# A change to a kernel

A Trainium2 kernel in raw Bass. Each change is traced through the code before it is run; then its result is given, and at the end why.

## The inputs

From the reference program:

~~~python
kernel_name = 'mk_seq_preln_d1_jaxref_r4_0fe826'
_drawn_inputs = setup_inputs
def setup_inputs(seed: int=0):
    np.random.seed(seed)
    _w = jnp.asarray
    def _L0_attn_setup():
        import jax, jax.numpy as jnp
        import numpy as np
        N_HEADS = 16
        key = jax.random.key(seed)
        ks = jax.random.split(key, 6)
        B, C, E = (2, 512, 256)
        s = 1.0 / np.sqrt(E)
        return {'x': jax.random.normal(ks[0], (B, C, E), jnp.float32), 'Wq': jax.random.normal(ks[1], (E, E), jnp.float32) * s, 'Wk': jax.random.normal(ks[2], (E, E), jnp.float32) * s, 'Wv': jax.random.normal(ks[3], (E, E), jnp.float32) * s, 'Wo': jax.random.normal(ks[4], (E, E), jnp.float32) * s, 'bo': jnp.zeros((E,), jnp.float32)}
    _L0_attn_in = _L0_attn_setup()
    def _L0_ffn_setup():
        import jax, jax.numpy as jnp
        import numpy as np
        BLOCK_SIZE = 32
        FP6_E2M3_MAX = 7.5
        def _build_fp6_e2m3_grid():
            vals = set()
            for bits in range(64):
                s = bits >> 5 & 1
                e = bits >> 3 & 3
                m = bits & 7
                v = m / 8.0 if e == 0 else (1.0 + m / 8.0) * 2.0 ** (e - 1)
                vals.add(-v if s else v)
            return np.array(sorted(vals), dtype=np.float32)
        _GRID = jnp.asarray(_build_fp6_e2m3_grid())
        def _nearest_on_grid(x, grid):
            idx = jnp.clip(jnp.searchsorted(grid, x), 0, grid.shape[0] - 1)
            idx_lo = jnp.maximum(idx - 1, 0)
            v_hi = grid[idx]
            v_lo = grid[idx_lo]
            return jnp.where(jnp.abs(x - v_lo) <= jnp.abs(x - v_hi), v_lo, v_hi)
        def _mx_quantize(t, eps=1e-30):
            rows, K = t.shape
            blocks = t.reshape(rows, K // BLOCK_SIZE, BLOCK_SIZE)
            scales = jnp.maximum(jnp.max(jnp.abs(blocks), axis=-1) / FP6_E2M3_MAX, eps)
            q = _nearest_on_grid(blocks / scales[..., None], _GRID)
            return (q, scales)
        key = jax.random.key(seed)
        k1, k2, k3 = jax.random.split(key, 3)
        x = jax.random.normal(k1, (8, 2048, 256), dtype=jnp.float32)
        weight = jax.random.normal(k2, (256, 256), dtype=jnp.float32) * 0.02
        bias = jax.random.normal(k3, (256,), dtype=jnp.float32) * 0.02
        return {'x': x, 'weight': weight, 'bias': bias}
    _L0_ffn_in = _L0_ffn_setup()
    _d = {'L0_attn_x': _L0_attn_in['x'], 'L0_attn_Wq': _L0_attn_in['Wq'], 'L0_attn_Wk': _L0_attn_in['Wk'], 'L0_attn_Wv': _L0_attn_in['Wv'], 'L0_attn_Wo': _L0_attn_in['Wo'], 'L0_attn_bo': _L0_attn_in['bo'], 'L0_ffn_weight': _L0_ffn_in['weight'], 'L0_ffn_bias': _L0_ffn_in['bias']}
    _x0 = _d['L0_attn_x']
    _d['L0_attn_x'] = jax.random.normal(jax.random.fold_in(jax.random.key(seed), 1), (4, 2048, 256), dtype=_x0.dtype)
    del _x0
    return _d
def setup_inputs(seed=0):
    import zlib
    import numpy as np
    out = dict(_drawn_inputs(seed))
    spreads = {'L0_attn_bo': (0.0, 0.1)}
    factors = {'L0_ffn_bias': 2.938}
    for name, (base, spread) in spreads.items():
        noise = np.random.default_rng([zlib.crc32(name.encode()), seed]).standard_normal(out[name].shape)
        drawn = base * np.exp(spread * noise) if base else spread * noise
        out[name] = jnp.asarray(drawn.astype(out[name].dtype))
    for name, factor in factors.items():
        out[name] = (out[name] * factor).astype(out[name].dtype)
    return out
~~~

## The kernel

This version passes the check below. Parts that the changes do not touch are left out, as marked.

~~~python
import concourse.bass as bass
from concourse import mybir
from contextlib import ExitStack
F32 = mybir.dt.float32
BF16 = mybir.dt.bfloat16
I32 = mybir.dt.int32
ALU = mybir.AluOpType
ACT = mybir.ActivationFunctionType
AX = mybir.AxisListType
P = 128
B, C, E = 4, 2048, 256
H, D = 16, 16
HG = 4
NG = B * H // HG
CHUNK = 512
NCH = B * C // CHUNK
TILES = CHUNK // P
QC = C // CHUNK
KB = C // P
EH = E // P
LEVELS = 3
ROWS = 6 * D
VW = D + 1
# ... lines 24 to 26 left out
LOWEST = -3e38
# ... lines 28 to 32 left out
QC_ORDER = list(range(QC - 1, 1, -1)) + [0, 1]
def key_blocks(qc):
    diagonal, full = [TILES * qc + j for j in range(TILES)], list(range(TILES * qc))
# ... lines 36 to 39 left out
    return mixed + full
STEPS = [(qc, kb) for qc in QC_ORDER for kb in key_blocks(qc)]
NS = len(STEPS)
STARTS = [s for s in range(NS) if s == 0 or STEPS[s][0] != STEPS[s - 1][0]]
ENDS = [s - 1 for s in STARTS[1:]] + [NS - 1]
DIAGONAL = [s for s, (qc, kb) in enumerate(STEPS) if kb >= TILES * qc]
# ... lines 46 to 68 stand in the diff
    return CHUNK - max(kb - TILES * qc, 0) * P
def piece_width(n4):
    t, c = PIECES[n4 // HG]
# ... lines 72 to 78 stand in the diff
    for s in range(len(room)):
        limit = sum(room[:s + 1]) / sum(room) * sum(cost)
        mine = []
        while n4 < NP * HG and done + cost[n4] / 2 <= limit and room[s]:
            mine.append(n4)
            done += cost[n4]
            n4 += 1
        at.append(mine)
    assert n4 == NP * HG
# ... lines 88 to 94 stand in the diff
def layer_kernel(nc, x, wq, wk, wv, wo, bo, wf, bf, out):
    qk_scratch = nc.dram_tensor("qk_scratch", [2, LEVELS, E, B * C], BF16, kind="Internal").ap()
    v_scratch = nc.dram_tensor("v_scratch", [B, QC, H // HG, P, TILES * HG * VW], F32, kind="Internal").ap()
    ctx_scratch = nc.dram_tensor("ctx_scratch", [B, QC, H // HG, P, TILES * HG * D], F32, kind="Internal").ap()
    x_dram = x.rearrange("b (n j p) e -> (b n) p j e", p=P, j=TILES)
    out_dram = out.rearrange("b (n j p) e -> (b n) p j e", p=P, j=TILES)
    with ExitStack() as stack:
        def sbuf(name, shape, dt=F32):
            return stack.enter_context(nc.sbuf_tensor(name, [P] + shape, dt))
        def sem(name):
            return stack.enter_context(nc.semaphore(name))
        ident = sbuf("ident", [P])
        identb = sbuf("identb", [P], BF16)
        maskb = sbuf("maskb", [P], BF16)
        zerob = sbuf("zerob", [CHUNK], BF16)
        eps = sbuf("eps", [1])
        w_q = sbuf("w_q", [EH, E])
        w_k = sbuf("w_k", [EH, E])
        w_v = sbuf("w_v", [EH, E])
        w_o = sbuf("w_o", [EH, E])
        w_f = sbuf("w_f", [EH, E])
        w_fT = sbuf("w_fT", [EH, E])
        bias_o = sbuf("bias_o", [E])
        bias_f = sbuf("bias_f", [E])
        ones_row = sbuf("ones_row", [P])
        x_in = [sbuf(f"x_in{u}", [TILES, E]) for u in range(2)]
        stats = sbuf("stats", [TILES, 6])
        moments = sbuf("moments", [TILES, 2])
        deviation = sbuf("deviation", [TILES])
        inv_dev = sbuf("inv_dev", [TILES])
        ARENA = 16 * 1024
        arena = sbuf("arena", [ARENA])
        taken = [0]
        def view(n):
            a = taken[0]
            taken[0] += n
            assert taken[0] <= ARENA
            return arena[:, a:a + n]
        xn = [view(TILES * E).rearrange("p (j e) -> p j e", j=TILES) for u in range(2)]
        xnT = [view(EH * CHUNK).rearrange("p (e n) -> p e n", e=EH) for u in range(2)]
        rest = [view(CHUNK) for m in range(4)]
        parts = [[view(LEVELS * CHUNK // 2).bitcast(BF16).rearrange("p (l n) -> p l n", l=LEVELS)
                  for m in range(4)] for u in range(2)]
# ... lines 138 to 153 stand in the diff
        taken[0] = 0
        ctx_in = [view(TILES * E).rearrange("p (j e) -> p j e", j=TILES) for u in range(2)]
        ctxT = view(EH * CHUNK).rearrange("p (e n) -> p e n", e=EH)
        xdT = view(EH * CHUNK).rearrange("p (e n) -> p e n", e=EH)
        x_mid = [view(TILES * E).rearrange("p (j e) -> p j e", j=TILES) for u in range(2)]
# ... lines 159 to 164 left out
        y_out = [probs[u][:, 0:TILES * E // CHUNK, :].rearrange("p a (j e) -> p (a j) e", e=E) for u in range(2)]
        NB = TILES * E // BLOCK
        HALF = TILES * E // 2
        block_max = sbuf("block_max", [NB])
        block_scale = [sbuf(f"block_scale{u}", [NB]) for u in range(2)]
        inv_scale = sbuf("inv_scale", [NB])
        psum = stack.enter_context(nc.psum_tensor("psum", [P, 8, CHUNK], F32))
        bank = [psum[:, i, :] for i in range(8)]
        acc_bank, turn_bank = bank[ACC_BANK], bank[TURN_BANK]
        turned_x, proj_bank, v_bank = psum[:, 0:2, :], bank[2:4], bank[4]
        turned_ctx, turned_xd, attn_pair, ffn_pair = psum[:, 0:2, :], psum[:, 2:4, :], psum[:, 4:6, :], bank[6:8]
# ... lines 176 to 179 left out
        vchain = sem("vchain")
# ... lines 181 to 196 left out
        kq_loaded = [[sem(f"kq_loaded{u}_{c}") for c in range(QC)] for u in range(2)]
        v_loaded = [sem(f"v_loaded{u}") for u in range(2)]
        row_loaded = [sem(f"row_loaded{u}") for u in range(2)]
# ... lines 200 to 202 left out
        piece_used = sem("piece_used")
        neg_ready = sem("neg_ready")
        rows_turned = sem("rows_turned")
        rows_ready = sem("rows_ready")
        scores_ready = sem("scores_ready")
# ... lines 208 to 212 left out
        ctx_ready = sem("ctx_ready")
# ... lines 214 to 223 left out
        dev2_ready = sem("dev2_ready")
# ... lines 225 to 245 left out
        def done(eng, semaphore, value):
            eng.wait_ge(semaphore, value + unit[semaphore.name])
        def wait_alone(eng, semaphore, value):
            eng.wait_ge(semaphore, value)
            eng.sem_inc(waits_passed, 1)
        def done_alone(eng, semaphore, value):
            wait_alone(eng, semaphore, value + unit[semaphore.name])
        def chunk_steps(eng, step, deep, loop_end=NCH):
            first = (deep - 1) + (deep - 1) % 2
# ... lines 255 to 261 left out
        def before_first(g):
            return isinstance(g, int) and g < 0
        def first_use(chunk):
            return isinstance(chunk[1], int) and chunk[1] == 0
        def steps(eng, step, finish):
# ... lines 267 to 272 left out
            half = NG // 2 - 1
            for p in range(TURN_LAG, NS + TURN_LAG):
                step(2 * half, half, 0, p, 1)
            for p in range(TURN_LAG, NS):
                step(2 * half + 1, half, 1, p, 0)
            finish(NG - 1)
        def groups(eng, body):
            with eng.Fori(0, NG // 2 - 1) as i:
                body(i * 2, i, 0, False, False)
                body(i * 2 + 1, i, 1, False, False)
            i = NG // 2 - 1
# ... lines 284 to 286 left out
        def _(sp):
            for semaphore, n in started:
                sp.sem_inc(semaphore, n)
            def load_weights():
                for w_sb, w in ((w_q, wq), (w_k, wk), (w_v, wv), (w_o, wo)):
                    sp.dma_start(w_sb[:, :, :], w.rearrange("(e p) n -> p e n", p=P)).then_inc(weights_loaded, 16)
                sp.dma_start(w_f[:, :, :], wf.rearrange("(e p) n -> p e n", p=P)).then_inc(weights_loaded, 16)
                sp.dma_start(bias_o[0:1, :], bo.rearrange("(a n) -> a n", a=1)).then_inc(weights_loaded, 16)
                sp.dma_start(bias_f[0:1, :], bf.rearrange("(a n) -> a n", a=1)).then_inc(weights_loaded, 16)
            K_STACK = ((0, 3, 0, 1), (3, 2, 0, 1), (5, 1, 0, 1))
            Q_STACK = ((0, 3, 0, 0), (3, 2, 1, 0), (5, 1, 2, 0))
            def load_rows(g, half, u, c):
                batch_tokens = (g // QC) * C + c * CHUNK
                head_row = (g % QC) * HG * D
                for which, rows, stack_ in ((0, q_rows, Q_STACK), (1, k_rows, K_STACK)):
                    for first, count, part, step in stack_:
# ... lines 303 to 311 stand in the diff
                             .rearrange("a c g p n -> (a g p) c n")).then_inc(v_loaded[u], 16)
            def first_rows(k):
                g, c = divmod(k - ROWS_STEP, QC)
                if g == 0 and c == 0:
                    for u in range(2):
                        done_alone(sp, qk_stored[u], 64 * QC // 2)
                        done_alone(sp, v_stored[u], 16 * QC // 2)
                if 0 <= g < 2:
                    load_rows(g, 0, g, QC - 1 - c)
                    if c == QC - 1:
                        load_values(g, g)
            def load_store(new, middle, old):
                if new:
                    n, half, u = new
                    if not first_use(new):
                        wait_alone(sp, xn_ready, n - 1)
                    sp.dma_start(x_in[u][:, :, :], x_dram[bass.ds(n, 1), :, :, :].rearrange("a p j e -> (a p) j e")
                                 ).then_inc(x_loaded[u], 16)
                    if isinstance(n, int) and n == 0:
                        load_weights()
                if old:
                    n, half, u = old
                    for m in range(4):
                        wait_alone(sp, low_ready, n * 4 + m + 1)
                        sp.dma_start(
                            qk_scratch[m // 2, :, (m % 2) * P:(m % 2 + 1) * P, bass.ds(n * CHUNK, CHUNK)]
                            .rearrange("l p n -> p l n"), parts[u][m]).then_inc(qk_stored[u], 16)
                    wait_alone(sp, v_copied, n * 2 + 2)
                    sp.dma_start(
                        v_scratch.rearrange("b c g p n -> (b c) p g n")[bass.ds(n, 1), :, :, :]
                        .rearrange("a p g n -> (a p) g n"),
# ... lines 343 to 359 stand in the diff
                    for v in range(2):
                        done_alone(sp, ctx_stored[v], 16 * NG * QC // 2)
                if not first_use(new):
                    wait_alone(sp, ctx_turned, n - 1)
                for g in range(H // HG):
                    src = ctx_scratch.rearrange("b c g p n -> (b c) g p n")[bass.ds(n, 1), g, :, :]
                    sp.dma_start(ctx_in[u][:, :, g * HG * D:(g + 1) * HG * D],
                                 src.rearrange("a p (j n) -> (a p) j n", j=TILES)).then_inc(ctx_loaded[u], 16)
                if not first_use(new):
                    wait_alone(sp, mid_x_ready, n - 1)
                sp.dma_start(x_in[u][:, :, :], x_dram[bass.ds(n, 1), :, :, :].rearrange("a p j e -> (a p) j e")
                             ).then_inc(x_again[u], 16)
            def feed(g, half, u, last_pair, last):
                def refill(c, step):
                    if not last_pair:
                        wait_alone(sp, scores_ready, (g * NS + step + 1) * HG)
                        load_rows(g + 2, half + 1, u, c)
                def store_ctx(j):
                    done_alone(sp, ctx_ready, g * QC + j + 1)
                    sp.dma_start(
# ... lines 380 to 394 stand in the diff
                    done_alone(sp, values_done, g * NS + NS + 1)
                    load_values(g + 2, u)
                if last:
                    for v in range(2):
                        done_alone(sp, ctx_stored[v], 16 * (NG * QC // 2 - 2))
                        load_c((v, 0, v))
                store_ctx(3)
            groups(sp, feed)
            def load_store_c(new, middle, old, oldest):
                if new and not first_use(new):
                    load_c(new)
                if oldest:
                    n, half, u = oldest
                    done_alone(sp, y_ready, n + 1)
                    sp.dma_start(out_dram[bass.ds(n, 1), :, :, :].rearrange("a p j e -> (a p) j e"), y_out[u]
                                 ).then_inc(y_stored[u], 16)
            chunk_steps(sp, load_store_c, 4)
            for u in range(2):
                done_alone(sp, y_stored[u], 16 * NCH // 2)
        @block.gpsimd
        def _(pool):
# ... lines 416 to 425 left out
            for u in range(2):
                nc.gpsimd.memset(k_rows[u][ROWS:ROWS + LEVELS, :, :], 1.0).then_inc(one_rows_ready, 1)
                pool.wait_ge(one_rows_ready, u + 1)
            def low_parts(new, old):
                if old:
                    n, half, u = old
                    for m in range(4):
                        pool.wait_ge(mid_ready, n * 4 + m + 1)
                        nc.gpsimd.tensor_tensor(out=parts[u][m][:, 2, :], in0=rest[m], in1=parts[u][m][:, 1, :],
                                                op=ALU.subtract).then_inc(low_ready, 1)
            chunk_steps(pool, low_parts, 2)
            def mask(g, half, u, last_pair, last):
                for d, s in enumerate(DIAGONAL):
                    qc, kb = STEPS[s]
                    j = kb - TILES * qc
                    wait_alone(pool, probs_ready, (g * NS + s) * HG + HG)
# ... lines 442 to 448 left out
            def elementwise(new, middle, old):
                if middle:
# ... lines 451 to 457 left out
                    for a in range(2):
# ... lines 459 to 461 left out
                        nc.gpsimd.tensor_tensor(
# ... lines 463 to 465 left out
                            .broadcast_to([P, NB // 2, BLOCK]), op=ALU.mult).then_inc(xd_ready, 1)
            chunk_steps(pool, elementwise, 3)
        @block.scalar
        def _(act):
# ... lines 470 to 517 left out
            def stage_b(g, half, u, p, more):
                group, s, parity = (g, p, u) if p < NS else (g + 1, p - NS, 1 - u)
                kind = parity if more > 1 or (p < NS and more) else LAST_GROUP
                a = CHUNK - step_width(s)
                done(act, values_done, group * NS + s - NPROBS + 2)
                for h in range(HG):
                    n = s * HG + h
                    act.wait_ge(scores_ready, group * NS * HG + n + 1)
                    nc.scalar.activation(probs[s % NPROBS][:, h, a:CHUNK],
                                         bank[ring_bank(SCORE_BANKS, kind, n)][:, a:CHUNK],
                                         ACT.Exp, scale=SCALE).then_inc(probs_ready, 1)
                for j, end in enumerate(ENDS):
                    if p == end + COPY_LAG and not before_first(g):
                        copy_acc(g * QC + j, g * NS + end + 1)
            steps(act, stage_b, lambda g: copy_acc(g * QC + QC - 1, g * NS + NS))
            def stage_c(new, middle, old):
# ... lines 534 to 538 left out
                if old:
                    n, half, u = old
                    act.wait_ge(xd_turned, n + 1)
                    done(act, ffn_ready, n)
# ... lines 543 to 545 left out
                    act.wait_ge(var2_ready, n + 1)
                    nc.scalar.activation(deviation[:, :], moments[:, :, 1], ACT.Sqrt, bias=eps[:, 0:1]
                                         ).then_inc(dev2_ready, 1)
            chunk_steps(act, stage_c, 3)
        @block.vector
        def _(dve):
# ... lines 552 to 558 stand in the diff
            def link(instruction):
                links[0] += 1
                instruction.then_inc(weights_chain, 1)
                dve.wait_ge(weights_chain, links[0])
            def chained(base, per, order):
                count = [0]
                def link_(instruction):
                    count[0] += 1
                    assert count[0] <= per
                    instruction.then_inc(vchain, 1)
                    dve.wait_ge(vchain, base + order * per + count[0])
                return link_
            def quantise(t, lo, hi, amax, scale, inv, blocks, link, link_hi):
                t3 = t.rearrange("p (a b) -> p a b", b=BLOCK)
                link(nc.vector.tensor_reduce(amax, t3, AX.X, ALU.max, apply_absolute_value=True))
                link(nc.vector.tensor_scalar(scale, amax, 1.0 / FP6_MAX, MIN_SCALE, ALU.mult, ALU.max))
                link(nc.vector.reciprocal(inv, scale))
                link(nc.vector.tensor_tensor(out=t3, in0=t3, in1=inv[:, :, None].broadcast_to([P, blocks, BLOCK]),
                                             op=ALU.mult))
                link(nc.vector.tensor_scalar(lo.bitcast(I32), t.bitcast(I32), EXPONENT, None, ALU.bitwise_and))
                link_hi(nc.vector.tensor_scalar(hi, lo, 1.0, ROUND + 0.125, ALU.max, ALU.mult))
                link(nc.vector.tensor_scalar(lo, lo, 1.0, ROUND, ALU.max, ALU.mult))
# ... lines 581 to 586 left out
            def round_weights():
                for total, shift in ((w_even, w_lo), (w_odd, w_hi)):
                    link(nc.vector.tensor_tensor(out=total, in0=wf_flat, in1=shift, op=ALU.add))
                    link(nc.vector.tensor_tensor(out=total, in0=total, in1=shift, op=ALU.subtract))
                link(nc.vector.tensor_tensor(out=w_even, in0=w_even, in1=w_odd, op=ALU.min))
                nc.vector.tensor_tensor(out=wf_flat.rearrange("p (a b) -> p a b", b=BLOCK),
                                        in0=w_even.rearrange("p (a b) -> p a b", b=BLOCK),
                                        in1=block_scale[0][:, 0:WB][:, :, None].broadcast_to([P, WB, BLOCK]),
                                        op=ALU.mult).then_inc(wf_ready, 1)
            def copy_turned_weights():
                dve.wait_ge(wf_turned, 1)
                nc.vector.tensor_copy(w_fT[:, :, :], bank[MAX_BANKS[-1]].rearrange("p (e n) -> p e n", e=EH)
                                      ).then_inc(wfT_ready, 1)
            def take_piece(group, u, n4):
                t, c = PIECES[n4 // HG]
# ... lines 602 to 608 stand in the diff
            def stage_a(new, old):
                def left(m):
                    n, half, u = old
                    dve.wait_ge(high_ready, n * 4 + m + 1)
                    if not (isinstance(n, int) and n == 0):
                        dve.wait_ge(low_ready, n * 4 + m - 3)
                    nc.vector.tensor_tensor(out=rest[m], in0=proj_bank[m % 2], in1=parts[u][m][:, 0, :],
                                            op=ALU.subtract).then_inc(rest_ready, 1)
                if new:
                    n, half, u = new
                    link_ = chained(base_a, PER_A, n)
                    dve.wait_ge(x_loaded[u], half * 16 + 16)
                    for j in range(TILES):
                        ins = nc.vector.bn_stats(stats[:, j, :], x_in[u][:, j, :])
                    link_(ins)
                    dve.sem_inc(waits_passed, 1)
                    for j in range(TILES):
                        ins = nc.vector.bn_aggr(moments[:, j, :], stats[:, j, :])
                    ins.then_inc(var_ready, 1)
                k = new[0] if new else NCH
                pieces = FIRST_PIECES_AT[k] if isinstance(k, int) else []
                def take(slot):
                    for n4 in share(pieces, slot, SLOTS):
                        take_piece(0, 0, n4)
                if isinstance(k, int) and k == PIECES_STEP:
# ... lines 634 to 638 left out
                if new:
                    dve.wait_ge(dev_ready, n + 1)
                    link_(nc.vector.reciprocal(inv_dev[:, :], deviation[:, :]))
                    if not first_use(new):
                        dve.wait_ge(xn_turned, n - 1)
                    for j in range(TILES):
                        ins = nc.vector.tensor_scalar(xn[u][:, j, :], x_in[u][:, j, :], moments[:, j, 0:1],
                                                      inv_dev[:, j:j + 1], ALU.subtract, ALU.mult)
                    ins.then_inc(xn_ready, 1)
# ... lines 648 to 651 left out
                    take(2 + m)
                if isinstance(k, int) and k == WEIGHTS_STEP:
                    scale_weights()
                if isinstance(k, int) and k == WEIGHTS_STEP + 1:
                    round_weights()
# ... lines 657 to 683 stand in the diff
                nc.vector.reciprocal(inv_den[:, :, :], turned[:, :, :, D]).then_inc(den_inverted, 1)
                dve.wait_ge(den_inverted, g * QC + j + 1)
                done(dve, ctx_stored[j % 2], (g * (QC // 2) + j // 2) * 16)
                nc.vector.tensor_tensor(out=ctx_out[j % 2][:, :, :, :], in0=turned[:, :, :, 0:D],
# ... lines 688 to 707 stand in the diff
            def stage_c(new, middle, old):
                if middle:
                    n, half, u = middle
                    link_ = chained(base_c, PER_C, n)
                    def link_hi(instruction):
                        instruction.then_inc(round_ready, 1)
                        dve.wait_ge(round_ready, n + 1)
                    dve.wait_ge(x_again[u], half * 16 + 16)
                    dve.wait_ge(attn_ready, n + 1)
                    if not first_use(middle):
                        done(dve, y_ready, n - 1)
# ... lines 719 to 721 left out
                    for j in range(TILES):
                        ins = nc.vector.bn_stats(stats[:, j, :], x_mid[u][:, j, :])
                    ins.then_inc(mid_x_ready, 1)
                    wait_alone(dve, mid_x_ready, n + 1)
                    for j in range(TILES):
                        ins = nc.vector.bn_aggr(moments[:, j, :], stats[:, j, :])
                    ins.then_inc(var2_ready, 1)
                    dve.wait_ge(dev2_ready, n + 1)
                    link_(nc.vector.reciprocal(inv_dev[:, :], deviation[:, :]))
                    if not first_use(middle):
                        dve.wait_ge(xd_ready, n * 2 - 2)
                    for j in range(TILES):
                        ins = nc.vector.tensor_scalar(xn2[u][:, j * E:(j + 1) * E], x_mid[u][:, j, :],
                                                      moments[:, j, 0:1], inv_dev[:, j:j + 1],
                                                      ALU.subtract, ALU.mult)
                    link_(ins)
                    quantise(xn2[u], lo_round, hi_round[u], block_max[:, :], block_scale[u][:, :],
                             inv_scale[:, :], NB, link_, link_hi)
                    link_(nc.vector.tensor_tensor(out=even_sum[u], in0=xn2[u], in1=lo_round, op=ALU.add))
                    nc.vector.tensor_tensor(out=even_sum[u], in0=even_sum[u], in1=lo_round, op=ALU.subtract
                                            ).then_inc(even_ready, 1)
                if old:
                    n, half, u = old
                    done(dve, ffn_ready, n + 1)
                    done(dve, y_stored[u], half * 16)
# ... lines 747 to 759 left out
        def _(pe):
# ... lines 761 to 763 left out
            def max_piece(group, u, n4, wait_bank=True):
                t, c = PIECES[n4 // HG]
                h = n4 % HG
                diagonal = c == t // TILES
                width = piece_width(n4)
# ... lines 769 to 775 stand in the diff
                    ins = nc.tensor.matmul(dst[:, width - P:width], identb[:, :], maskb[:, :],
                                           start=False, stop=True)
                ins.then_inc(piece_ready, 1)
            def turn_weights():
                pe.wait_ge(wf_ready, 1)
                for o in range(EH):
                    for e in range(EH):
                        ins = nc.tensor.transpose(bank[MAX_BANKS[-1]][:, e * E + o * P:e * E + (o + 1) * P],
                                                  w_f[:, o, e * P:(e + 1) * P], ident[:, :])
                ins.then_inc(wf_turned, 1)
            def stage_a(new, old):
                k = new[0] if new else NCH
                pieces = FIRST_PIECES_AT[k] if isinstance(k, int) else []
                def make(slot):
                    for n4 in share(pieces, slot, SLOTS):
                        if first_of_chunk(n4):
                            pe.wait_ge(kq_loaded[0][PIECES[n4 // HG][1]], KQ_DMAS * 16)
                        if n4 == RING - 1:
                            pe.wait_ge(wfT_ready, 1)
                        max_piece(0, 0, n4, wait_bank=False)
                def project(m):
                    n, half, u = old
                    if not (isinstance(n, int) and n == 0 and m < 2):
                        pe.wait_ge(rest_ready, n * 4 + m - 1)
                    w = (w_q, w_k)[m // 2]
                    for e in range(EH):
                        ins = nc.tensor.matmul(proj_bank[m % 2], w[:, e, (m % 2) * P:(m % 2 + 1) * P],
                                               xnT[u][:, e, :], start=(e == 0), stop=(e == EH - 1))
                    ins.then_inc(proj_ready, 1)
                def project_v(j2):
# ... lines 806 to 808 left out
                    for j in range(2):
                        for e in range(EH):
                            t = 2 * j2 + j
                            ins = nc.tensor.matmul(v_bank[:, j * E:(j + 1) * E],
                                                   xnT[u][:, e, t * P:(t + 1) * P], w_v[:, e, :],
                                                   start=(e == 0), stop=(e == EH - 1))
                    ins.then_inc(v_ready, 1)
                if old:
                    pe.wait_ge(xnT_ready, old[0] + 1)
                    project(0)
                    if isinstance(k, int) and k == PIECES_STEP:
# ... lines 820 to 829 left out
                if new:
                    n, half, u = new
                    pe.wait_ge(xn_ready, n + 1)
                    for e in range(EH):
                        for j in range(TILES):
                            ins = nc.tensor.transpose(turned_x[:, e, j * P:(j + 1) * P],
                                                      xn[u][:, j, e * P:(e + 1) * P], ident[:, :])
                    ins.then_inc(xn_turned, 1)
                if old:
                    project_v(1)
                    make(5)
            chunk_steps(pe, stage_a, 2, ROWS_STEP)
            pe.wait_ge(xnT_ready, NCH)
            pe.wait_ge(rest_ready, 4 * NCH)
# ... lines 844 to 852 stand in the diff
            def head_scores(g, u, s, h, kind):
# ... lines 854 to 864 stand in the diff
                a = max(kb - TILES * qc, 0) * P
                if s in DIAGONAL:
                    pe.wait_ge(probs_masked, g * len(DIAGONAL) + DIAGONAL.index(s) + 1)
                else:
                    pe.wait_ge(probs_ready, (g * NS + s) * HG + HG)
                if s in STARTS:
                    done(pe, acc_copied, g * QC + STARTS.index(s))
                for h in range(HG):
                    ins = nc.tensor.matmul(psum[32 * h:32 * h + VW, ACC_BANK, a:CHUNK],
                                           v_in[u][:, kb, h * VW:(h + 1) * VW], probs[s % NPROBS][:, h, a:CHUNK],
                                           start=(s in STARTS), stop=(s in ENDS))
                ins.then_inc(values_done, 1)
            def turn_acc(cc):
                done(pe, acc_copied, cc + 1)
                done(pe, ctx_ready, cc)
                for j in range(TILES):
# ... lines 881 to 899 stand in the diff
                    elif more:
# ... lines 901 to 915 stand in the diff
                    values(g + 1, 1 - u, p - 1 - NS)
                elif not before_first(g):
                    values(g, u, p - 1)
            def finish(g):
                values(g, g % 2, NS - 1)
                turn_acc(g * QC + QC - 1)
            steps(pe, stage_b, finish)
            pe.wait_ge(probs_ready, HG * NG * NS)
            def linear(banks, xT, w, bias):
                for a in range(2):
                    nc.tensor.matmul(banks[a], ones_row[0:1, :], bias[0:1, None, :].broadcast_to([1, 2, E]),
                                     start=True, stop=False)
                    for j in range(2):
                        for e in range(EH):
                            t = 2 * a + j
                            ins = nc.tensor.matmul(banks[a][:, j * E:(j + 1) * E], xT[:, e, t * P:(t + 1) * P],
                                                   w[:, e, :], start=False, stop=(j == 1 and e == EH - 1))
                return ins
            def stage_c(new, middle, old):
                if new:
                    n, half, u = new
                    pe.wait_ge(ctx_loaded[u], half * 64 + 64)
                    for e in range(EH):
                        for j in range(TILES):
                            ins = nc.tensor.transpose(turned_ctx[:, e, j * P:(j + 1) * P],
                                                      ctx_in[u][:, j, e * P:(e + 1) * P], ident[:, :])
                    ins.then_inc(ctx_turned, 1)
                if old:
                    n, half, u = old
                    done(pe, xdT_ready, n)
                    for a in range(2):
                        pe.wait_ge(xd_ready, n * 2 + a + 1)
                        for e in range(EH):
                            for j in (2 * a, 2 * a + 1):
                                ins = nc.tensor.transpose(turned_xd[:, e, j * P:(j + 1) * P],
                                                          xd[u][:, j, e * P:(e + 1) * P], ident[:, :])
                    ins.then_inc(xd_turned, 1)
# ... lines 953 to 983 left out
~~~

## The check

Each version is built for the chip and then run in the instruction-level simulator with its race detector on. The run must end, and the outputs must be finite and agree with the reference within bounds. A version can fail by a data race, a semaphore race, a deadlock, NaN or inf, wrong values, a read of memory that it has not written, or a refusal by the build. The simulator fills memory that was never written with NaN and refuses most reads of bytes that still belong to an earlier tile. The race detector takes semaphore waits and drains, with what follows from them, as order. Queue order serves between TensorE's matmuls and transposes, except in the row-tile case below; on another engine it does not order a compute instruction's write after an earlier compute instruction's read, whatever the distance. It also counts as data races, when nothing orders them, two engines on one PSUM bank and 32-partition quadrant, reads included; two matmuls from different row tiles of one tiling mode into one bank and quadrant; and two Pool instructions in which different Q7 cores both read or both write the same 16 partitions, the cores being counted from each operand's start partition. A wait on an engine's compute instruction covers its earlier compute instructions. Most reads of SBUF or PSUM bytes last written under another tensor's name are refused, padding included.

## Change 1, to the kernel above

~~~diff
--- before.py
+++ after.py
@@ -46,23 +46,28 @@
 NPROBS = 4
 COPY_LAG = 2
 TURN_LAG = 4
-PIECES = [(t, c) for c in reversed(range(QC)) for t in range(TILES * c, KB)]
+LATE, EARLY = 0, 1
+HALF_TILES = KB // 2
+HALF_OF = [EARLY if t < HALF_TILES else LATE for t in range(KB)]
+PIECES = [(t, c) for part in (LATE, EARLY) for c in reversed(range(QC)) for t in range(TILES * c, KB)
+          if HALF_OF[t] == part]
 NP = len(PIECES)
+NP_LATE = sum(HALF_OF[t] == LATE for t, c in PIECES) * HG
 KQ_DMAS = 12
-MAX_FIRST, MAX_LAST = 0, 35
-MAX_ROWS_STEP = 36
 RING = 3
 SCORE_BANKS, ACC_BANK, TURN_BANK, MAX_BANKS = [0, 1, 2], 3, 4, [5, 6, 7]
 LAST_GROUP = 2
-LAST_BANKS = SCORE_BANKS[1:] + SCORE_BANKS[:1] + MAX_BANKS
+LAST_FIRST = (TURN_LAG + 1) * HG
+LAST_BANKS = SCORE_BANKS + MAX_BANKS
 def ring_bank(banks, kind, n):
-    return LAST_BANKS[n % len(LAST_BANKS)] if kind == LAST_GROUP else banks[(n + kind) % RING]
+    if kind == LAST_GROUP and n >= LAST_FIRST:
+        return LAST_BANKS[(n - LAST_FIRST) % len(LAST_BANKS)]
+    return banks[(n + kind % 2) % RING] if kind != LAST_GROUP else banks[(n + 1) % RING]
 def heads_before(kind, n, heads):
-    size = len(LAST_BANKS) if kind == LAST_GROUP else RING
-    if n >= size:
-        return n - size + 1
-    if kind:
-        return min(n - RING + 1, 0)
+    if kind == LAST_GROUP and n >= LAST_FIRST + len(LAST_BANKS):
+        return n - len(LAST_BANKS) + 1
+    if kind or n >= RING:
+        return n - RING + 1
     return max(m - heads + 1 for m in range(heads) if (m + 1) % RING in range(n + 1))
 def step_width(s):
     qc, kb = STEPS[s]
@@ -72,7 +77,7 @@
     return CHUNK if c < t // TILES else (t % TILES + 1) * P
 def first_of_chunk(n4):
     t, c = PIECES[n4 // HG]
-    return n4 % HG == 0 and t == TILES * c
+    return n4 % HG == 0 and t == max(TILES * c, HALF_TILES)
 def spread_pieces(room):
     cost = [piece_width(n4) + 64 for n4 in range(NP * HG)]
     at, done, n4 = [], 0, 0
@@ -88,7 +93,11 @@
     return at
 def share(pieces, slot, slots):
     return pieces[slot * len(pieces) // slots:(slot + 1) * len(pieces) // slots]
-PIECES_AT = spread_pieces([step_width(s) if MAX_FIRST <= s <= MAX_LAST else 0 for s in range(NS)])
+PIECES_AT = spread_pieces([step_width(p % NS) if p >= TURN_LAG else 0 for p in range(NS + TURN_LAG)])
+LATE_SPLIT = min(p for p in range(NS) if NP_LATE - 1 in PIECES_AT[p])
+LATE_TURN = LATE_SPLIT + 1
+EARLY_SPLIT, EARLY_TURN = TURN_LAG, TURN_LAG + 1
+assert LATE_TURN < NS - 2
 ROWS_STEP, WEIGHTS_STEP, PIECES_STEP = QC + 2, QC + 2, QC + 4
 FIRST_PIECES_AT = spread_pieces([int(k >= PIECES_STEP) for k in range(NCH + 1)])
 SLOTS = 6
@@ -138,16 +147,16 @@
         v_out = [view(H // HG * TILES * HG * VW).rearrange("p (g j h d) -> p g j h d", g=H // HG, j=TILES, h=HG)
                  for u in range(2)]
         k_rows = [sbuf(f"k_rows{u}", [HG, C], BF16) for u in range(2)]
-        q_rows = [sbuf(f"q_rows{u}", [HG, C], BF16) for u in range(2)]
+        q_rows = [sbuf(f"q_rows{u}", [2, HG, C // 2], BF16) for u in range(2)]
         v_in = [sbuf(f"v_in{u}", [KB, HG * VW]) for u in range(2)]
         probs = [sbuf(f"probs{u}", [HG, CHUNK]) for u in range(2)]
         probs += [arena[:, ARENA - k * HG * CHUNK:ARENA - (k - 1) * HG * CHUNK]
                   .rearrange("p (h n) -> p h n", h=HG) for k in (1, 2)]
         acc_sb = sbuf("acc_sb", [CHUNK])
-        max_parts = sbuf("max_parts", [HG, KB, QC])
-        maxima = sbuf("maxima", [HG * KB])
-        neg_rest = sbuf("neg_rest", [HG * KB])
-        neg_max = sbuf("neg_max", [LEVELS, HG * KB], BF16)
+        max_parts = sbuf("max_parts", [2, HG, HALF_TILES, QC])
+        maxima = sbuf("maxima", [2, HG * HALF_TILES])
+        neg_rest = sbuf("neg_rest", [2, HG * HALF_TILES])
+        neg_max = sbuf("neg_max", [LEVELS, 2, HG * HALF_TILES], BF16)
         max_rows = sbuf("max_rows", [2, P], BF16)
         inv_den = sbuf("inv_den", [TILES, HG])
         ctx_out = [sbuf(f"ctx_out{u}", [TILES, HG, D]) for u in range(2)]
@@ -303,9 +312,13 @@
                         for r in range(count):
                             src = qk_scratch[which, part + step * r, bass.ds(head_row, HG * D),
                                              bass.ds(batch_tokens, CHUNK)]
+                            dst = rows[u][(first + r) * D:(first + r + 1) * D]
+                            if which == 0:
+                                dst = dst[:, 1 - c // 2, :, (c % 2) * CHUNK:(c % 2 + 1) * CHUNK]
+                            else:
+                                dst = dst[:, :, c * CHUNK:(c + 1) * CHUNK]
                             sp.dma_start(
-                                rows[u][(first + r) * D:(first + r + 1) * D, :, c * CHUNK:(c + 1) * CHUNK],
-                                src.rearrange("(h r) n -> r h n", h=HG)).then_inc(kq_loaded[u][c], 16)
+                                dst, src.rearrange("(h r) n -> r h n", h=HG)).then_inc(kq_loaded[u][c], 16)
             def load_values(g, u):
                 sp.dma_start(v_in[u][:, :, :].rearrange("p (c j) d -> p c (j d)", c=QC),
                              v_scratch[bass.ds(g // QC, 1), :, bass.ds(g % QC, 1), :, :]
@@ -343,17 +356,18 @@
                         v_out[u].rearrange("p g j h d -> p g (j h d)")).then_inc(v_stored[u], 16)
                 if new and isinstance(new[0], int):
                     first_rows(new[0])
-            def load_max_rows(u):
+            def load_max_rows(u, part):
                 for l in range(LEVELS):
-                    src = max_rows[(l % 2) * 64:(l % 2) * 64 + HG * KB, l // 2, :]
-                    sp.dma_start(q_rows[u][ROWS + l:ROWS + l + 1, :, :].rearrange("o h (t n) -> o (h t) n", n=P),
+                    first = (l % 2) * 2 * HG * HALF_TILES + part * HG * HALF_TILES
+                    src = max_rows[first:first + HG * HALF_TILES, l // 2, :]
+                    sp.dma_start(q_rows[u][ROWS + l:ROWS + l + 1, part, :, :].rearrange("o h (t n) -> o (h t) n", n=P),
                                  src).then_inc(row_loaded[u], 16)
             chunk_steps(sp, load_store, 3, ROWS_STEP)
             for u in range(2):
                 done_alone(sp, qk_stored[u], 64 * NCH // 2)
                 done_alone(sp, v_stored[u], 16 * NCH // 2)
             wait_alone(sp, rows_ready, 1)
-            load_max_rows(0)
+            load_max_rows(0, LATE)
             def load_c(new):
                 n, half, u = new
                 if isinstance(n, int) and n == 2:
@@ -380,15 +394,17 @@
                         ctx_scratch[bass.ds(g // QC, 1), QC_ORDER[j], bass.ds(g % QC, 1), :, :]
                         .rearrange("a g p n -> (a g p) n"),
                         ctx_out[j % 2][:, :, :, :].rearrange("p j h d -> p (j h d)")).then_inc(ctx_stored[j % 2], 16)
+                wait_alone(sp, rows_ready, 2 * g + 2)
+                load_max_rows(u, EARLY)
                 refill(3, ENDS[0])
                 store_ctx(0)
                 refill(2, ENDS[1])
                 store_ctx(1)
+                if not last:
+                    wait_alone(sp, rows_ready, 2 * g + 3)
+                    wait_alone(sp, scores_ready, g * NS * HG + 1)
+                    load_max_rows(1 - u, LATE)
                 store_ctx(2)
-                if not last:
-                    wait_alone(sp, rows_ready, g + 2)
-                    wait_alone(sp, scores_ready, g * NS * HG + 1)
-                    load_max_rows(1 - u)
                 refill(1, ENDS[3])
                 refill(0, ENDS[3])
                 if not last_pair:
@@ -552,7 +568,8 @@
             nc.vector.memset(eps[:, :], EPS)
             for u in range(2):
                 nc.vector.memset(v_out[u][:, :, :, :, D:VW], 1.0)
-            nc.vector.memset(max_parts[:, :, :, :], LOWEST)
+            nc.vector.memset(max_parts[:, :, :, :, :], LOWEST)
+            nc.vector.memset(neg_max[:, :, :, :], 0.0)
             nc.vector.memset(zerob[:, :], 0.0)
             nc.vector.memset(ones_row[0:1, :], 1.0).then_inc(ones_ready, 1)
             links = [0]
@@ -602,7 +619,7 @@
                 h = n4 % HG
                 width = piece_width(n4)
                 dve.wait_ge(piece_ready, group * (NP * HG) + n4 + 1)
-                return nc.vector.tensor_reduce(max_parts[:, h, t, c:c + 1], bank[ring_bank(MAX_BANKS, u, n4)][:, 0:width], AX.X,
+                return nc.vector.tensor_reduce(max_parts[:, HALF_OF[t], h, t % HALF_TILES, c:c + 1], bank[ring_bank(MAX_BANKS, u, n4)][:, 0:width], AX.X,
                                                ALU.max).then_inc(piece_used, 1)
             PER_A = 2
             base_a = 0
@@ -657,27 +674,29 @@
             chunk_steps(dve, stage_a, 2, ROWS_STEP)
             PER_B = 4
             base_b = base_a + PER_A * NCH
-            def split_maxima(group):
-                link_ = chained(base_b, PER_B, group)
-                dve.wait_ge(piece_used, group * (NP * HG) + NP * HG)
-                link_(nc.vector.tensor_reduce(maxima[:, :], max_parts[:, :, :, :].rearrange("p h t c -> p (h t) c"),
+            def split_maxima(group, part):
+                link_ = chained(base_b, PER_B, group * 2 + part)
+                dve.wait_ge(piece_used, group * (NP * HG) + (NP_LATE if part == LATE else NP * HG))
+                link_(nc.vector.tensor_reduce(maxima[:, part, :],
+                                              max_parts[:, part, :, :, :].rearrange("p h t c -> p (h t) c"),
                                               AX.X, ALU.max))
-                dve.wait_ge(rows_turned, group)
-                link_(nc.vector.tensor_scalar(neg_max[:, 0, :], maxima[:, :], -1.0, None, ALU.mult))
-                link_(nc.vector.scalar_tensor_tensor(out=neg_rest[:, :], in0=maxima[:, :], scalar=-1.0,
-                                                     in1=neg_max[:, 0, :], op0=ALU.mult, op1=ALU.subtract))
-                link_(nc.vector.tensor_copy(neg_max[:, 1, :], neg_rest[:, :]))
-                nc.vector.tensor_tensor(out=neg_max[:, 2, :], in0=neg_rest[:, :], in1=neg_max[:, 1, :],
-                                        op=ALU.subtract).then_inc(neg_ready, 1)
-            def copy_rows(group, loaded):
-                dve.wait_ge(rows_turned, group + 1)
+                if not (isinstance(group, int) and group == 0 and part == LATE):
+                    dve.wait_ge(rows_turned, group * 2 + part)
+                link_(nc.vector.tensor_scalar(neg_max[:, 0, part, :], maxima[:, part, :], -1.0, None, ALU.mult))
+                link_(nc.vector.scalar_tensor_tensor(out=neg_rest[:, part, :], in0=maxima[:, part, :], scalar=-1.0,
+                                                     in1=neg_max[:, 0, part, :], op0=ALU.mult, op1=ALU.subtract))
+                link_(nc.vector.tensor_copy(neg_max[:, 1, part, :], neg_rest[:, part, :]))
+                nc.vector.tensor_tensor(out=neg_max[:, 2, part, :], in0=neg_rest[:, part, :],
+                                        in1=neg_max[:, 1, part, :], op=ALU.subtract).then_inc(neg_ready, 1)
+            def copy_rows(group, part, loaded):
+                dve.wait_ge(rows_turned, group * 2 + part + 1)
                 if loaded is not None:
                     dve.wait_ge(*loaded)
                 nc.vector.tensor_copy(max_rows[:, 0, :], turn_bank.bitcast(BF16)[:, 0:P])
                 nc.vector.tensor_copy(max_rows[0:HG * KB, 1, :],
                                       psum[0:HG * KB, TURN_BANK, :].bitcast(BF16)[:, P:2 * P]).then_inc(rows_ready, 1)
-            split_maxima(0)
-            copy_rows(0, None)
+            split_maxima(0, LATE)
+            copy_rows(0, LATE, None)
             def normalise(g, j):
                 turned = turn_bank.rearrange("p (j h d) -> p j h d", j=TILES, h=HG)
                 done(dve, acc_turned, g * QC + j + 1)
@@ -688,20 +707,20 @@
                                         in1=inv_den[:, :, :, None].broadcast_to([P, TILES, HG, D]),
                                         op=ALU.mult).then_inc(ctx_ready, 1)
             def stage_b(g, half, u, p, more):
-                if p < NS and more >= 1:
+                if more and not before_first(g):
                     for n4 in PIECES_AT[p]:
                         take_piece(g + 1, 1 - u, n4)
-                elif p >= NS and more >= 2:
-                    for n4 in PIECES_AT[p - NS]:
-                        take_piece(g + 2, u, n4)
                 for j, end in enumerate(ENDS):
                     if p == end + TURN_LAG and not before_first(g):
                         normalise(g, j)
-                if more >= 1:
-                    if p == MAX_LAST:
-                        split_maxima(g + 1)
-                    if p == MAX_ROWS_STEP:
-                        copy_rows(g + 1, (row_loaded[u], half * 48 + 48))
+                if p == EARLY_SPLIT:
+                    split_maxima(g, EARLY)
+                if p == EARLY_TURN:
+                    copy_rows(g, EARLY, (row_loaded[u], half * 96 + 48))
+                if more and p == LATE_SPLIT:
+                    split_maxima(g + 1, LATE)
+                if more and p == LATE_TURN:
+                    copy_rows(g + 1, LATE, (row_loaded[u], half * 96 + 96))
             steps(dve, stage_b, lambda g: normalise(g, QC - 1))
             PER_C = 9
             base_c = base_b + PER_B * NG
@@ -769,7 +788,7 @@
                 if wait_bank or n4 >= RING:
                     pe.wait_ge(piece_used, group * (NP * HG) + heads_before(u, n4, NP * HG))
                 dst = bank[ring_bank(MAX_BANKS, u, n4)]
-                ins = nc.tensor.matmul(dst[:, 0:width], q_rows[u][0:ROWS, h, t * P:(t + 1) * P],
+                ins = nc.tensor.matmul(dst[:, 0:width], q_rows[u][0:ROWS, HALF_OF[t], h, t % HALF_TILES * P:(t % HALF_TILES + 1) * P],
                                        k_rows[u][0:ROWS, h, c * CHUNK:c * CHUNK + width],
                                        start=True, stop=not diagonal)
                 if diagonal:
@@ -844,9 +863,9 @@
             pe.wait_ge(v_copied, 2 * NCH)
             nc.tensor.matmul(acc_bank, zerob[:, 0:P], zerob[:, :], start=True, stop=True
                              ).then_inc(values_done, 1)
-            def turn_maxima(group):
-                pe.wait_ge(neg_ready, group + 1)
-                flat = neg_max[:, :, :].rearrange("p l n -> p (l n)")
+            def turn_maxima(group, part):
+                pe.wait_ge(neg_ready, group * 2 + part + 1)
+                flat = neg_max[:, :, :, :].rearrange("p l f n -> p (l f n)")
                 nc.tensor.transpose(turn_bank.bitcast(BF16)[:, 0:P], flat[:, 0:P], identb[:, :])
                 nc.tensor.transpose(psum[0:HG * KB, TURN_BANK, :].bitcast(BF16)[:, P:2 * P], flat[:, P:P + HG * KB],
                                     identb[:, :]).then_inc(rows_turned, 1)
@@ -854,11 +873,13 @@
                 qc, kb = STEPS[s]
                 a = CHUNK - step_width(s)
                 n = s * HG + h
+                if kind == LAST_GROUP and n == LAST_FIRST + RING:
+                    pe.wait_ge(piece_used, NG * NP * HG)
                 if not isinstance(g, int) or g * NS * HG + n >= RING:
                     pe.wait_ge(probs_ready, g * NS * HG + heads_before(kind, n, NS * HG))
                 nc.tensor.matmul(bank[ring_bank(SCORE_BANKS, kind, n)][:, a:CHUNK],
                                  k_rows[u][0:ROWS + LEVELS, h, kb * P:(kb + 1) * P],
-                                 q_rows[u][0:ROWS + LEVELS, h, qc * CHUNK + a:(qc + 1) * CHUNK],
+                                 q_rows[u][0:ROWS + LEVELS, 1 - qc // 2, h, qc % 2 * CHUNK + a:(qc % 2 + 1) * CHUNK],
                                  start=True, stop=True).then_inc(scores_ready, 1)
             def values(g, u, s):
                 qc, kb = STEPS[s]
@@ -881,19 +902,17 @@
                     ins = nc.tensor.transpose(turn_bank[:, j * P:(j + 1) * P], acc_sb[:, j * P:(j + 1) * P],
                                               ident[:, :])
                 ins.then_inc(acc_turned, 1)
-            turn_maxima(0)
+            turn_maxima(0, LATE)
             pe.wait_ge(row_loaded[0], 48)
             pe.wait_ge(one_rows_ready, 2)
             for h in range(HG):
                 head_scores(0, 0, 0, h, 0)
             def stage_b(g, half, u, p, more):
+                if p + 1 == STARTS[2]:
+                    pe.wait_ge(row_loaded[u], half * 96 + 96)
                 if p + 1 == NS and more:
-                    pe.wait_ge(row_loaded[1 - u], (half + u) * 48 + 48)
-                pieces, ahead, parity, loads = [], g + 1, 1 - u, half + u + 1
-                if p < NS and more >= 1:
-                    pieces = PIECES_AT[p]
-                elif p >= NS and more >= 2:
-                    pieces, ahead, parity, loads = PIECES_AT[p - NS], g + 2, u, half + 2
+                    pe.wait_ge(row_loaded[1 - u], (half + u) * 96 + 48)
+                pieces = PIECES_AT[p] if more and not before_first(g) else []
                 for h in range(HG):
                     if p + 1 < NS:
                         head_scores(g, u, p + 1, h, u if more else LAST_GROUP)
@@ -901,15 +920,18 @@
                         head_scores(g + 1, 1 - u, p + 1 - NS, h, 1 - u if more > 1 else LAST_GROUP)
                     for n4 in share(pieces, h, HG):
                         if first_of_chunk(n4):
-                            pe.wait_ge(kq_loaded[parity][PIECES[n4 // HG][1]], loads * KQ_DMAS * 16)
-                        max_piece(ahead, parity, n4)
+                            pe.wait_ge(kq_loaded[1 - u][PIECES[n4 // HG][1]], (half + u + 1) * (KQ_DMAS * 16))
+                        max_piece(g + 1, 1 - u, n4)
                 for j, end in enumerate(ENDS):
                     if p == end + TURN_LAG and not before_first(g):
-                        pe.wait_ge(rows_ready, g + 2 if p > MAX_ROWS_STEP else g + 1)
+                        pe.wait_ge(rows_ready, 2 * g + 2 + (1 if more and p > LATE_TURN else 0))
                         turn_acc(g * QC + j)
-                if p == MAX_ROWS_STEP and more:
+                if p == EARLY_TURN:
+                    done(pe, ctx_ready, g * QC)
+                    turn_maxima(g, EARLY)
+                if more and p == LATE_TURN:
                     done(pe, ctx_ready, g * QC + sum(end + TURN_LAG <= p for end in ENDS))
-                    turn_maxima(g + 1)
+                    turn_maxima(g + 1, LATE)
                 if p - 1 >= NS:
                     if p - 1 == NS:
                         pe.wait_ge(v_loaded[1 - u], (half + u) * 16 + 16)
~~~

### Trace

1. Hunks, in order.
- Constants: `PIECES` is split into LATE and EARLY parts, `NP_LATE` is new, and `ring_bank`, `heads_before` and `LAST_BANKS` are rewritten (PSUM banks 0-2, 5-7).
- `first_of_chunk` changes its t.
- `PIECES_AT` now covers p 4..43, with the new steps `LATE_SPLIT`, `LATE_TURN`, `EARLY_SPLIT`, `EARLY_TURN`.
- `q_rows`, `max_parts`, `maxima`, `neg_rest` and `neg_max` gain a half axis.
- `load_rows` and `load_max_rows` get new destinations; `kq_loaded` and `row_loaded` are counted.
- `feed` does two row loads per group, on `rows_ready` 2g+2 and 2g+3.
- DVE: new memsets; `take_piece`, `split_maxima(group, part)`, `copy_rows(group, part, loaded)` and the `stage_b` schedule change.
- PE: `max_piece`, `turn_maxima`, `head_scores` and the `stage_b` waits change.

2. Sizes. NG = 16, `QC_ORDER` = [3,2,0,1], step counts 16, 12, 4, 8, so NS = 40, STARTS = 0,16,28,32 and ENDS = 15,27,31,39. LATE pieces: c=3 has t 12..15, and c=2, 1, 0 have t 8..15 each: 28 tiles, NP_LATE = 112. EARLY pieces: c=1 t 4..7 and c=0 t 0..7, 12 tiles. NP = 40, or 160 heads as before. `first_of_chunk` hits t = 12, 8, 8, 8, all in LATE, so each chunk's load is waited for before its first use.

3. Where does `LATE_SPLIT` fall? Late cost is 14592 of 19968 per head, 0.731 of the room 17408, about 12720. Room through p=31 is 11136+1280 plus or minus the unprinted order within chunk 3, so the split is near p = 31 or 32 and the turn near 32 or 33. The assertion `LATE_TURN < NS - 2` (38) holds.

4. Row layout. `flat` has 3*2*4*8 = 192 columns, turned as 128 and 64. Level l, part f lies at l*64+f*32. `first = (l % 2) * 64 + part * 32`, 32 rows, second index l // 2: this matches. The destination `q_rows[...][part]` has 4 heads by 8 tiles = 32 rows of 128. For qc 3 and 2, `1 - qc // 2` = 0 = LATE; for 1 and 0 it is EARLY. The load uses `1 - c // 2` too, so the halves agree.

5. Is `neg_max` EARLY read at the first turn before it is written? `nc.vector.memset(neg_max[:, :, :, :], 0.0)` writes it under that name, and the chained waits and `neg_ready` put it before PE's read.

6. Can DVE rewrite `neg_max` under a transpose? Turns are counted in the order (0,LATE)=1, (0,EARLY)=2, (1,LATE)=3. `split_maxima(group, part)` waits for `rows_turned` at group*2+part, hence all earlier turns, before its first write of `neg_max`. That suspicion falls away.

7. `max_rows` against its loads. Each group adds 48+48 to `row_loaded[u]`. The EARLY copy waits for half*96+48 (its LATE load done), the next LATE copy for half*96+96. PE waits for +96 at p=27, before the scores of step 28 (qc 0), and for the other parity's +48 at p=39. The counts agree.

8. Can the turns of bank 4 deadlock? `turn_acc` runs at p = 19, 31, 35, 43. With `more` and p > LATE_TURN it waits for 2g+3, otherwise 2g+2. The early turn at p=5 waits for `ctx_ready` g*QC, reached by the normalise at p=43 of the previous group. SP waits for `rows_ready` 2g+2 at the start of `feed`, raised at p=5, and for 2g+3 after `store_ctx(1)`, whose normalise is at p=31. At a shared p both engines handle the accumulator before the maxima. No cycle appears.

9. Last group's banks. Heads 17, 18, 19 use banks 0, 1, 2. Head 20 uses bank 0 after `heads_before` = 18, so head 17 is read. Head 23 enters bank 5 after `piece_used` 16*160 = 2560, the total. Head 26 returns to bank 0 after 21 heads, so head 20 is read. The scores for group 15 steps 0..3 at `more` = 1 use LAST_GROUP below 20, that is (n+1)%3, the same as parity 1. These agree.

10. Buffers refilled under readers? Pieces of g end at p=43 of g-1, before step 15 of g, so `refill(3, ENDS[0])` cannot precede them; `scores_ready` of a later PE instruction covers them. The LATE rows of 1-u are loaded only after `scores_ready` g*160+1, past all scores of g-1.

11. The `vchain` count. `chained(base, per, order)` waits for `base + order * per + count`. In stage B `link_` is called four times per split (reduce, negate, remainder, copy), PER_B = 4, order = group*2+part. Order 0 waits for base_b+1..4, and order 31 (group 15, EARLY) for base_b+125..128. The splits run in order: one LATE before the loop, 16 EARLY, 15 more LATE, which is 32. Inside stage B the bases fit.

12. Does stage C start from the same total? The unchanged line is `base_c = base_b + PER_B * NG` = base_b+64, while `vchain` stands at base_b+128 after order 31. For n=0 the first stage C link raises it to base_b+129 and waits for base_b+65, which passed long ago. The ninth waits for base_b+73. The surplus of 64 stays through n=15, since both sides advance with each link. No stage C link holds anything.

13. Does another wait order those pairs? `link_(nc.vector.reciprocal(inv_dev[:, :], deviation[:, :]))` is followed by `tensor_scalar(xn2[u]...)` reading `inv_dev`; between them stands only `dve.wait_ge(xd_ready, n * 2 - 2)`, about older Pool work. In `quantise`, `tensor_reduce(amax, ...)` is followed directly by `tensor_scalar(scale, amax, ...)`, then `reciprocal(inv, scale)`, with nothing but the void waits. `link_hi` uses `round_ready` and orders only one point late in the chain. The Trainium skill's VectorE page says the DRAIN does not make a same-engine read-after-write safe; a semaphore wait or an explicit drain orders it. So `block_max`, `block_scale`, `inv_scale` and `inv_dev` are read with no order after their writes.

14. Could it be something other than a data race? The stale waits are satisfied, so nothing hangs. All `vchain` increments come from DVE in sequence, and the value waited for was met long before, so the fault lies in the data accesses. The simulated values may even be right.

15. Forecast: stages A and B run clean on the printed lines. The two splits per group double the stage B links to 128 while `base_c` allows 64, so every `vchain` wait in stage C is empty from its first chunk, and dependent Vector instructions such as reciprocal to `tensor_scalar` are unordered on every schedule. The race detector should report a data race there.

Verdict before the run: it fails with a data race (chance of passing: 3 in 100).

### Result

The version failed with a data race.

~~~text
RaceCondition: Single-core race (core 0)
READ(inv_dev) without proper synchronization with prior op WRITE(inv_dev) which is DVE instruction #3215, but this READ is only synchronized with DVE instructions through #3214.
Prior Instruction I-7160 : DVE Reciprocal wait:S[dev2_ready]>=1 out=[dt.float32@inv_dev_set:[[4, 128], [1, 4]]] in=[dt.float32@deviation_set:[[4, 128], [1, 4]]]  update:S[vchain]++1
Current Instruction I-7162 : DVE TensorScalarPtr wait:S[vchain]>=97 out=[dt.float32@arena_set+6144:[[16384, 128], [1, 256]]] in=[dt.float32@arena_set+4096:[[16384, 128], [1, 256]], dt.float32@moments_set:[[8, 128], [1, 1]], dt.float32@inv_dev_set:[[4, 128], [1, 1]]] op0=AluOpType.subtract reverse0=False op1=AluOpType.mult reverse1=False apply_transpose=False is_tensor_scalar_addr=False is_scalar_tensor_tensor=False is_tensor_tensor_scan=False negate_second_output=False 
~~~

## Trying a fix

Steps 12 and 13 found this. Here `base_b` is 2*16 = 32 and `base_c` 32 + 4*16 = 96, hence the reader's `S[vchain]>=97`; the count already stood at 32 + 128 = 160. Reciprocal I-7160 makes it 161, which `base_c` must require: two splits per group.

~~~diff
--- before.py
+++ after.py
@@ -724,5 +724,5 @@
             steps(dve, stage_b, lambda g: normalise(g, QC - 1))
             PER_C = 9
-            base_c = base_b + PER_B * NG
+            base_c = base_b + PER_B * NG * 2
             def stage_c(new, middle, old):
                 if middle:
~~~

With `base_c` = 32 + 128 = 160, the first stage C link waits for 161, the value that its own instruction reaches, and the later links keep step. Should a left-out stage C path use fewer than nine links per chunk, the base would expose a deadlock, but `PER_C` is unchanged and passed before. The earlier stages ran up to this point without a report. The remaining risk is a wrong value or a later race that this one hid. Chance of passing: 90 in 100.

The patched version passed the check.

The run confirms that the new base passes the check; the patched version was not run on a chip. It cures the fault: the waits of stage C now count the writes just before them. It gives up no overlap that was sound and no part of the change. No further base on `vchain` is printed after stage C. The deadlock weighed in the forecast did not appear, and the nine links per chunk stand in printed lines.

## Why change 1 failed

The rule is on the Trainium skill's VectorE page: the DRAIN does not make a same-engine read-after-write safe, so the reader needs a wait that covers the write, or an explicit drain between the two. Before the change one split per group made the old base exact, and that protected these pairs. A chip is exposed too: the page reports stale per-partition scalar operands. That measurement used `tensor_reduce`; this exact pair was not run.

The trace in hindsight. The forecast before the first run was right. Steps 11 and 12 decided it, and step 13 named the reported pair.

Step 9 falls one step short in "steps 0..3" for the PE: p runs to 43 and the call passes `p + 1 - NS`, so PE makes the scores of group 15 for steps 0..4 there, heads 0 to 19. Its conclusion about the banks stands.

Step 3 rested partly on the left-out order in `key_blocks`. The patched version, which differs from the failing one in the base alone, settles the doubts about row layout, turns, banks and refills for this check. The further unordered pairs of step 13 follow from the same base and were not separately reported.

To carry over. When a change makes a chained helper run more often per group, recount its total increments and check every later phase's base on that semaphore. A base too low leaves later waits already met, so same-engine reads after writes lose their order without any hang.
